# A change to a kernel

A Trainium2 kernel in raw Bass. Each change is traced through the code before it is run; then its result is given, and at the end why.

## The inputs

From the reference program:

~~~python
kernel_name = 'mk_seq_postln_d1_jaxref_r8_f21b35'
~~~

The reference program's inputs, by name, type and shape:

~~~text
L0_attn_x: float32 [8, 512, 128]
L0_attn_Wq: float32 [128, 128]
L0_attn_bq: float32 [128]
L0_attn_Wk: float32 [128, 128]
L0_attn_bk: float32 [128]
L0_attn_Wv: float32 [128, 128]
L0_attn_bv: float32 [128]
L0_attn_Wo: float32 [128, 128]
L0_attn_bo: float32 [128]
L0_ffn_wf: float32 [128, 128]
L0_ffn_uf: float32 [128, 128]
L0_ffn_bf: float32 [128]
L0_ffn_wi: float32 [128, 128]
L0_ffn_ui: float32 [128, 128]
L0_ffn_bi: float32 [128]
L0_ffn_wc: float32 [128, 128]
L0_ffn_uc: float32 [128, 128]
L0_ffn_bc: float32 [128]
L0_ffn_wo: float32 [128, 128]
L0_ffn_uo: float32 [128, 128]
L0_ffn_bo: float32 [128]
L0_ffn_in_c: float32 [128]
~~~

## The kernel

This version passes the check below.

~~~python
from contextlib import ExitStack
import concourse.bass as bass
from concourse import mybir
ALU = mybir.AluOpType
ACT = mybir.ActivationFunctionType
F32 = mybir.dt.float32
F32R = mybir.dt.float32r
T = 8
N = 512
D = 128
C = N // D
DZ = D + 1
H_TILES = 4
DVE_AHEAD, POOL_AHEAD, ACT_AHEAD = 2, 3, 5
WC = 2
UNITS = [(t, 0, C) for t in range(T - 1)] + [(T - 1, 0, C // 2), (T - 1, C // 2, C)]
DVE_NORM = [0, 1, 1, 0, 1, 0, 1, 1, 2]
LN_EPS = 1e-5
Z_EPS = 1e-6
WK_T, WQ_T = range(2)
WV, WO_T = range(2)
GATES = 3
BQ, BF, BI, BC, C0, BV = range(6)
COLS = 6
BK_ROW, BOUT_ROW = range(2)
HIGH, LOW, ONE = 0, 32, 64
WARM_UP = 8
def build(nc, x, xt, w_kq, w_vo_in, w_gate, w_out, rows, att_row, out):
    with ExitStack() as ctx:
        def sb(name, shape, dt=F32):
            return ctx.enter_context(nc.sbuf_tensor(name, shape, dt))
        def bank(name):
            return ctx.enter_context(nc.psum_tensor(name, [D, N], F32))
        def sem(name):
            return ctx.enter_context(nc.semaphore(name))
        x_rows = sb("x_rows", [D, T, C, D])
        x_cols = sb("x_cols", [D, T, C, D])
        wkq = sb("wkq", [D, 2 * D + COLS])
        wvo_in = sb("wvo_in", [D, 2, D])
        wgate = sb("wgate", [D, 2 * GATES, D])
        wout = sb("wout", [D, 2, D])
        col = wkq[:, 2 * D:]
        row = sb("row", [LOW + 1, 2, D])
        batt = sb("batt", [D, D])
        ident = sb("ident", [D, D])
        ones_r = sb("ones_r", [D, D], F32R)
        minus_half = sb("minus_half", [D, C])
        minus_one = sb("minus_one", [D, 1])
        half_b = sb("half_b", [D, 2])
        s0 = sb("s0", [D, 1])
        first_b = sb("first_b", [D, GATES])
        wgate_hi = sb("wgate_hi", [D, 2 * GATES, D], F32R)
        wgate_lo = sb("wgate_lo", [D, 2 * GATES, D], F32R)
        uo_half = sb("uo_half", [D, D])
        bv_wide = sb("bv_wide", [D, D])
        w_vo = sb("w_vo", [D, D])
        bias_z = sb("bias_z", [D, DZ])
        eps_z = sb("eps_z", [D, DZ])
        row_hi = sb("row_hi", [LOW + 1, 2, D], F32R)
        row_parts = sb("row_parts", [D, 2, D], F32R)
        table = sb("table", [D, 1])
        k_exp = sb("k_exp", [D, 2, C, D])
        k_rows = sb("k_rows", [D, 2, C, D])
        q_exp = sb("q_exp", [D, 2, N])
        q_relu = sb("q_relu", [D, 2, N])
        q_cols = sb("q_cols", [D, 2, C, D])
        k_pair = sb("k_pair", [D, 2, D])
        k_sum = sb("k_sum", [D, 2, D])
        xk = sb("xk", [D, 2, D])
        kvo = sb("kvo", [D, 2, DZ])
        z_inv = sb("z_inv", [D, 2, C])
        x1 = sb("x1", [D, T, C, D])
        stats = sb("stats", [D, 2 * T, C, 6])
        mean_var = sb("mean_var", [D, 2 * T, C, 2])
        var_eps = sb("var_eps", [D, 2 * T, C])
        rstd = sb("rstd", [D, 2 * T, C])
        shift = sb("shift", [D, T, C])
        x1_cols = sb("x1_cols", [D, T, C, D])
        x1_hi = sb("x1_hi", [D, 2, N], F32R)
        x1_lo = sb("x1_lo", [D, 2, N], F32R)
        th_f = sb("th_f", [D, N])
        th_i = sb("th_i", [D, N])
        th_c = sb("th_c", [D, N])
        keep = sb("keep", [D, N])
        new = sb("new", [D, N])
        s = sb("s", [D, 2, C, D])
        s_hi = sb("s_hi", [D, 2, N], F32R)
        s_lo = sb("s_lo", [D, 2, N], F32R)
        h_rows = sb("h_rows", [D, H_TILES, C, D])
        ps_k, ps_q = bank("ps_k"), bank("ps_q")
        ps_f, ps_i, ps_c = bank("ps_f"), bank("ps_i"), bank("ps_c")
        ps_x1 = bank("ps_x1")
        ps_ctx = ctx.enter_context(nc.psum_tensor("ps_ctx", [D, 2, N], F32))
        ctx_view = ps_ctx[:, :, 0:2 * DZ].rearrange("p b (c d) -> p b c d", d=DZ)
        small = ps_ctx[:, 1, 2 * DZ:3 * DZ]
        out_banks = [ps_k[:], ps_q[:], ps_ctx[:, 0, :], ps_ctx[:, 1, :], ps_x1[:], ps_f[:], ps_i[:], ps_c[:]]
        kq_in, vo_in, gate_in, out_in = sem("kq_in"), sem("vo_in"), sem("gate_in"), sem("out_in")
        row_in, batt_in = sem("row_in"), sem("batt_in")
        x_rows_in = [sem(f"x_rows_in{t}") for t in range(T)]
        x_cols_in = [sem(f"x_cols_in{t}") for t in range(T)]
        ident_ok, ones_ok, minus_one_ok, pool_c = sem("ident_ok"), sem("ones_ok"), sem("minus_one_ok"), sem("pool_c")
        vecs_ok, rows_ok, eps_z_ok, dve_c = sem("vecs_ok"), sem("rows_ok"), sem("eps_z_ok"), sem("dve_c")
        split_hi, split_lo = sem("split_hi"), sem("split_lo")
        setup_mm, bias_z_ok, w_vo_ok, first_b_ok = sem("setup_mm"), sem("bias_z_ok"), sem("w_vo_ok"), sem("first_b_ok")
        k_mm, k_exp_ok, k_ok = sem("k_mm"), sem("k_exp_ok"), sem("k_ok")
        q_mm, q_exp_ok, q_relu_ok, q_ok = sem("q_mm"), sem("q_exp_ok"), sem("q_relu_ok"), sem("q_ok")
        k_pair_ok, k_sum_ok, xk_mm, xk_ok = sem("k_pair_ok"), sem("k_sum_ok"), sem("xk_mm"), sem("xk_ok")
        kvo_mm, kvo_ok = sem("kvo_mm"), sem("kvo_ok")
        ctx_mm, z_ok, y_ok = sem("ctx_mm"), sem("z_ok"), sem("y_ok")
        y_small_ok = sem("y_small_ok")
        st_ok, agg_ok, var_ok, rstd_ok, x1_ok = sem("st_ok"), sem("agg_ok"), sem("var_ok"), sem("rstd_ok"), sem("x1_ok")
        shift_ok = sem("shift_ok")
        x1t_mm, x1c_ok, x1hi_ok, x1lo_ok = sem("x1t_mm"), sem("x1c_ok"), sem("x1hi_ok"), sem("x1lo_ok")
        f_mm, i_mm, c_mm = sem("f_mm"), sem("i_mm"), sem("c_mm")
        f_ok, i_ok, c_ok = sem("f_ok"), sem("i_ok"), sem("c_ok")
        keep_ok, new_ok, s_ok, shi_ok, slo_ok = sem("keep_ok"), sem("new_ok"), sem("s_ok"), sem("shi_ok"), sem("slo_ok")
        out_mm, h_ok, w_ok, y2_ok, stored = sem("out_mm"), sem("h_ok"), sem("w_ok"), sem("y2_ok"), sem("stored")
        y2_act_ok, wp_ok = sem("y2_act_ok"), sem("wp_ok")
        block = ctx.enter_context(nc.Block())
        def rows_of(dram, t):
            return dram[t].rearrange("(p c) d -> p c d", c=C)
        def act_norms(units):
            return sum(c1 - c0 - mine for (_, c0, c1), mine in zip(UNITS[:units], DVE_NORM))
        def periods():
            def inside(v):
                return v if 0 <= v < T else None
            for n in range(T + 2):
                yield inside(n + 1), inside(n), inside(n - 1), inside(n - 2)
        @block.sync
        def _(sp):
            sp.dma_start(x_cols[:, 0], xt[0]).then_inc(x_cols_in[0], 16)
            sp.dma_start(row[:], rows.partition_broadcast(LOW + 1)).then_inc(row_in, 16)
            sp.dma_start(wvo_in[:], w_vo_in).then_inc(vo_in, 16)
            sp.dma_start(x_rows[:, 0], rows_of(x, 0)).then_inc(x_rows_in[0], 16)
            sp.dma_start(batt[:], att_row.partition_broadcast(D)).then_inc(batt_in, 16)
            sp.dma_start(wgate[:], w_gate).then_inc(gate_in, 16)
            for t in range(1, T):
                sp.dma_start(x_cols[:, t], xt[t]).then_inc(x_cols_in[t], 16)
                sp.dma_start(x_rows[:, t], rows_of(x, t)).then_inc(x_rows_in[t], 16)
                if t == 1:
                    sp.dma_start(wout[:], w_out).then_inc(out_in, 16)
            for u, (t, c0, c1) in enumerate(UNITS):
                sp.wait_ge(y2_ok, sum(DVE_NORM[:u + 1]))
                sp.wait_ge(y2_act_ok, act_norms(u + 1))
                sp.dma_start(rows_of(out, t)[:, c0:c1], x1[:, t, c0:c1]).then_inc(stored, 16)
            sp.wait_ge(stored, 16 * len(UNITS))
        @block.gpsimd
        def _(pool):
            nc.gpsimd.memset(minus_one[:], -1.0).then_inc(minus_one_ok, 1)
            nc.gpsimd.memset(ident[:], 0.0).then_inc(pool_c, 1)
            nc.gpsimd.memset(minus_half[:], -0.5).then_inc(pool_c, 1)
            pool.wait_ge(pool_c, 2)
            nc.gpsimd.affine_select(out=ident[:], in_=ident[:], compare_op=ALU.not_equal, fill=1.0, base=0,
                                    pattern=[[-1, D]], channel_multiplier=1).then_inc(ident_ok, 1)
            def key_sums(a):
                pool.wait_ge(k_ok, a + 1)
                if a >= 1:
                    pool.wait_ge(k_sum_ok, a)
                nc.gpsimd.tensor_tensor(k_pair[:], k_rows[:, a % 2, 0:2], k_rows[:, a % 2, 2:4], ALU.add).then_inc(k_pair_ok, 1)
                pool.wait_ge(k_pair_ok, a + 1)
                if a >= 2:
                    pool.wait_ge(kvo_mm, a - 1)
                nc.gpsimd.tensor_tensor(k_sum[:, a % 2], k_pair[:, 0], k_pair[:, 1], ALU.add).then_inc(k_sum_ok, 1)
            def reciprocal_root(n, t, c0=0, c1=C):
                pool.wait_ge(var_ok, n + 1)
                nc.gpsimd.tensor_tensor(rstd[:, t, c0:c1], var_eps[:, t, c0:c1], minus_half[:, c0:c1],
                                        ALU.pow).then_inc(rstd_ok, 1)
            def second_residual(t):
                pool.wait_ge(h_ok, t + 1)
                nc.gpsimd.tensor_tensor(x1[:, t, WC:], x1[:, t, WC:], h_rows[:, t % H_TILES, WC:], ALU.add).then_inc(wp_ok, 1)
            key_sums(0)
            for k, a, b, t in periods():
                if t is not None and 1 <= t < T - 1:
                    pool.wait_ge(shi_ok, t)
                    nc.gpsimd.tensor_tensor(s_lo[:, (t - 1) % 2], s[:, (t - 1) % 2].rearrange("p c d -> p (c d)"),
                                            s_hi[:, (t - 1) % 2].bitcast(F32), ALU.subtract).then_inc(slo_ok, 1)
                if b is not None:
                    reciprocal_root(b, b)
                if k is not None:
                    key_sums(k)
            for t in range(POOL_AHEAD):
                second_residual(t)
            for u, (t, c0, c1) in enumerate(UNITS):
                reciprocal_root(T + u, T + t, c0, c1)
                if t + POOL_AHEAD < T:
                    second_residual(t + POOL_AHEAD)
        @block.tensor
        def _(pe):
            def warm_up():
                pe.wait_ge(ones_ok, 1)
                for _ in range(WARM_UP):
                    nc.tensor.matmul(ps_f[:], ones_r[:], ones_r[:].unsqueeze(1).to_broadcast([D, C, D]),
                                     start=True, stop=True)
            def keys(a):
                if a == 0:
                    pe.wait_ge(kq_in, 16)
                pe.wait_ge(x_cols_in[a], 16)
                if a >= 1:
                    pe.wait_ge(k_exp_ok, a)
                    pe.wait_ge(k_ok, a)
                for c in range(C):
                    nc.tensor.matmul(ps_k[:, c * D:(c + 1) * D], x_cols[:, a, c], wkq[:, WK_T * D:(WK_T + 1) * D],
                                     start=(c == 0), stop=False, skip_group_check=True)
                if a == 0:
                    pe.wait_ge(rows_ok, 1)
                nc.tensor.matmul(ps_k[:], ones_r[:], row_parts[:, BK_ROW].unsqueeze(1).to_broadcast([D, C, D]),
                                 start=False, stop=True, skip_group_check=True).then_inc(k_mm, 1)
            def queries(a):
                if a >= 1:
                    pe.wait_ge(q_relu_ok, a)
                nc.tensor.matmul(ps_q[:], wkq[:, WQ_T * D:(WQ_T + 1) * D], x_cols[:, a].rearrange("p c d -> p (c d)"),
                                 start=True, stop=True).then_inc(q_mm, 1)
            def keys_x(a):
                pe.wait_ge(x_rows_in[a], 16)
                pe.wait_ge(k_ok, a + 1)
                if a >= 1:
                    pe.wait_ge(y_small_ok, a)
                for c in range(C):
                    mm = nc.tensor.matmul(small[:, 0:D], x_rows[:, a, c], k_rows[:, a % 2, c],
                                          start=(c == 0), stop=(c == C - 1))
                mm.then_inc(xk_mm, 1)
            def key_values(a):
                if a == 0:
                    pe.wait_ge(bias_z_ok, 1)
                    pe.wait_ge(w_vo_ok, 1)
                pe.wait_ge(k_sum_ok, a + 1)
                pe.wait_ge(xk_ok, a + 1)
                nc.tensor.matmul(small[:], k_sum[:, a % 2], bias_z[:], start=True, stop=False, skip_group_check=True)
                nc.tensor.matmul(small[:, 0:D], xk[:, a % 2], w_vo[:], start=False, stop=True,
                                 skip_group_check=True).then_inc(kvo_mm, 1)
            def context(b):
                pe.wait_ge(q_ok, b + 1)
                pe.wait_ge(kvo_ok, b + 1)
                if b >= 1:
                    pe.wait_ge(y_ok, b)
                for c in range(C):
                    mm = nc.tensor.matmul(ctx_view[:, c // 2, c % 2], q_cols[:, b % 2, c], kvo[:, b % 2],
                                          start=True, stop=True, skip_group_check=True)
                mm.then_inc(ctx_mm, 1)
            def x1_turned(b):
                if b == 0:
                    pe.wait_ge(ident_ok, 1)
                pe.wait_ge(x1_ok, b + 1)
                if b >= 1:
                    pe.wait_ge(x1c_ok, b)
                for c in range(C):
                    mm = nc.tensor.transpose(ps_x1[:, c * D:(c + 1) * D], x1[:, b, c], ident[:])
                mm.then_inc(x1t_mm, 1)
            gates = [(ps_f, f_ok, f_mm), (ps_i, i_ok, i_mm), (ps_c, c_ok, c_mm)]
            def gate_x_high(g, t):
                ps, used, _ = gates[g]
                if t == 0:
                    pe.wait_ge(split_lo, 1)
                if t >= 1:
                    pe.wait_ge(used, t)
                pe.wait_ge(x1hi_ok, t + 1)
                nc.tensor.matmul(ps[:], wgate_hi[:, g], x1_hi[:, t % 2], start=True, stop=False)
                nc.tensor.matmul(ps[:], wgate_lo[:, g], x1_hi[:, t % 2], start=False, stop=False)
            def gate_x_low(g, t):
                ps, _, done = gates[g]
                pe.wait_ge(x1lo_ok, t + 1)
                mm = nc.tensor.matmul(ps[:], wgate_hi[:, g], x1_lo[:, t % 2], start=False, stop=(t == 0))
                if t == 0:
                    mm.then_inc(done, 1)
            def gate_s_high(g, t):
                ps, u, last = gates[g][0], GATES + g, (t - 1) % 2
                pe.wait_ge(shi_ok, t)
                nc.tensor.matmul(ps[:], wgate_hi[:, u], s_hi[:, last], start=False, stop=False)
                nc.tensor.matmul(ps[:], wgate_lo[:, u], s_hi[:, last], start=False, stop=False)
            def gate_s_low(g, t):
                ps, _, done = gates[g]
                pe.wait_ge(slo_ok, t)
                nc.tensor.matmul(ps[:], wgate_hi[:, GATES + g], s_lo[:, (t - 1) % 2], start=False, stop=True).then_inc(done, 1)
            def gate_s(g, t):
                if t >= 1:
                    gate_s_high(g, t)
                    gate_s_low(g, t)
            def out_x(t):
                ps = out_banks[t]
                if t == 0:
                    pe.wait_ge(out_in, 16)
                    pe.wait_ge(k_ok, T)
                if t < 3:
                    pe.wait_ge(x1c_ok, t + 1)
                if t == 1:
                    pe.wait_ge(q_relu_ok, T)
                if t == 2:
                    pe.wait_ge(y_ok, T)
                    pe.wait_ge(y_small_ok, T)
                if t == 4:
                    pe.wait_ge(x1c_ok, T)
                if t >= T - GATES:
                    pe.wait_ge([f_ok, i_ok, c_ok][t - (T - GATES)], T)
                for c in range(C):
                    nc.tensor.matmul(ps[:, c * D:(c + 1) * D], x1_cols[:, t, c], wout[:, 0],
                                     start=(c == 0), stop=False, skip_group_check=True)
                nc.tensor.matmul(ps, ones_r[:], row_parts[:, BOUT_ROW].unsqueeze(1).to_broadcast([D, C, D]),
                                 start=False, stop=False, skip_group_check=True)
            def out_s(t):
                if t == 0:
                    pe.wait_ge(s_ok, T)
                for c in range(C):
                    mm = nc.tensor.matmul(out_banks[t][:, c * D:(c + 1) * D], s[:, (T - 1) % 2, c], uo_half[:],
                                          start=False, stop=(c == C - 1), skip_group_check=True)
                mm.then_inc(out_mm, 1)
            def setup_attention():
                pe.wait_ge(vo_in, 16)
                nc.tensor.matmul(ps_i[:, 0:D], wvo_in[:, WV], wvo_in[:, WO_T], start=True, stop=True,
                                 skip_group_check=True).then_inc(setup_mm, 1)
                pe.wait_ge(vecs_ok, 1)
                nc.tensor.matmul(ps_x1[:, 0:D], bv_wide[:], wvo_in[:, WO_T], start=True, stop=True,
                                 skip_group_check=True).then_inc(setup_mm, 1)
            def setup_gates():
                pe.wait_ge(gate_in, 16)
                for g in range(GATES):
                    mm = nc.tensor.matmul(ps_c[:, g:g + 1], wgate[:, GATES + g], col[:, C0:C0 + 1],
                                          start=True, stop=True, skip_group_check=True)
                mm.then_inc(setup_mm, 1)
            warm_up()
            keys(0)
            queries(0)
            setup_attention()
            for k, a, b, t in periods():
                if a == 0:
                    keys_x(a)
                    keys(k)
                    key_values(a)
                    context(a)
                    queries(k)
                    continue
                if k is not None:
                    keys(k)
                    if a == 1:
                        keys_x(a)
                    queries(k)
                if a == T - 1:
                    out_x(0)
                if t == T - 2:
                    out_x(1)
                if t is not None and t >= T - 3:
                    for g in range(GATES):
                        gate_x_high(g, t)
                    for g in range(GATES):
                        gate_x_low(g, t)
                elif t is not None:
                    for g in range(GATES):
                        gate_x_high(g, t)
                        gate_x_low(g, t)
                if a is not None and a > 1:
                    keys_x(a)
                if t is not None and t >= T - 2:
                    gate_s_high(0, t)
                    gate_s_high(1, t)
                    gate_s_low(0, t)
                    gate_s_low(1, t)
                elif t is not None:
                    gate_s(0, t)
                if a is not None:
                    key_values(a)
                    if a == 1:
                        setup_gates()
                if t is not None:
                    if t < T - 2:
                        gate_s(1, t)
                    gate_s(2, t)
                if a is not None:
                    context(a)
                if t == T - 2:
                    out_x(2)
                if b is not None:
                    x1_turned(b)
            out_x(3)
            out_x(4)
            for t in range(T):
                if t >= 5:
                    out_x(t)
                out_s(t)
        @block.scalar
        def _(act):
            act.dma_start(wkq[:], w_kq).then_inc(kq_in, 16)
            act.wait_ge(minus_one_ok, 1)
            nc.scalar.activation(table[:], minus_one[:], ACT.Exp)
            def key_exp(a):
                act.wait_ge(k_mm, a + 1)
                nc.scalar.activation(k_exp[:, a % 2].rearrange("p c d -> p (c d)"), ps_k[:], ACT.Exp,
                                     bias=minus_one[:, 0:1]).then_inc(k_exp_ok, 1)
            def query_exp(a):
                act.wait_ge(q_mm, a + 1)
                nc.scalar.activation(q_exp[:, a % 2], ps_q[:], ACT.Exp, bias=col[:, BQ:BQ + 1]).then_inc(q_exp_ok, 1)
                nc.scalar.activation(q_relu[:, a % 2], ps_q[:], ACT.Relu, bias=col[:, BQ:BQ + 1]).then_inc(q_relu_ok, 1)
            def tanh(ps, done, t, made, out_tile, scale, bias, ok):
                act.wait_ge(done, t + 1)
                if t >= 1:
                    act.wait_ge(made, t)
                nc.scalar.activation(out_tile[:], ps[:], ACT.Tanh, bias=bias, scale=scale).then_inc(ok, 1)
            def normalise(u):
                t, c0, c1 = UNITS[u]
                for c in range(c0 + DVE_NORM[u], c1):
                    act.wait_ge(shift_ok, u + 1)
                    nc.scalar.activation(x1[:, t, c], x1[:, t, c], ACT.Identity, bias=shift[:, t, c:c + 1],
                                         scale=rstd[:, T + t, c:c + 1]).then_inc(y2_act_ok, 1)
            def xk_copy(a):
                act.wait_ge(xk_mm, a + 1)
                nc.scalar.activation(xk[:, a % 2], small[:, 0:D], ACT.Copy).then_inc(xk_ok, 1)
            def x1_high(b):
                act.wait_ge(x1t_mm, b + 1)
                nc.scalar.activation(x1_hi[:, b % 2], ps_x1[:], ACT.Copy).then_inc(x1hi_ok, 1)
            def x1_whole(b):
                act.wait_ge(x1lo_ok, b + 1)
                nc.scalar.activation(x1_cols[:, b].rearrange("p c d -> p (c d)"), ps_x1[:],
                                     ACT.Copy).then_inc(x1c_ok, 1)
            act.wait_ge(kq_in, 16)
            key_exp(0)
            query_exp(0)
            act.wait_ge(setup_mm, 1)
            nc.scalar.activation(w_vo[:], ps_i[:, 0:D], ACT.Copy).then_inc(w_vo_ok, 1)
            for k, a, b, t in periods():
                if a == 0:
                    xk_copy(a)
                if k is not None:
                    key_exp(k)
                if a == 1:
                    xk_copy(a)
                if t is not None and t >= 1:
                    act.wait_ge(s_ok, t)
                    nc.scalar.activation(s_hi[:, (t - 1) % 2], s[:, (t - 1) % 2].rearrange("p c d -> p (c d)"),
                                         ACT.Copy).then_inc(shi_ok, 1)
                if t is not None:
                    x1_whole(t)
                if k is not None:
                    query_exp(k)
                if a == 0:
                    act.wait_ge(gate_in, 16)
                    nc.scalar.activation(wgate_hi[:, 0:GATES], wgate[:, 0:GATES], ACT.Copy)
                    nc.scalar.activation(wgate_hi[:, GATES:2 * GATES], wgate[:, GATES:2 * GATES], ACT.Copy,
                                         scale=0.5).then_inc(split_hi, 1)
                if a is not None and a > 1:
                    xk_copy(a)
                if t is not None:
                    tanh(ps_f, f_mm, t, keep_ok, th_f, 0.5, half_b[:, 0:1] if t else first_b[:, 0:1], f_ok)
                    tanh(ps_i, i_mm, t, new_ok, th_i, 0.5, half_b[:, 1:2] if t else first_b[:, 1:2], i_ok)
                    tanh(ps_c, c_mm, t, new_ok, th_c, 1.0, col[:, BC:BC + 1] if t else first_b[:, 2:3], c_ok)
                if b is not None:
                    x1_high(b)
            for t in range(len(UNITS) + ACT_AHEAD):
                if t < T:
                    act.wait_ge(out_mm, t + 1)
                    if t >= H_TILES:
                        act.wait_ge(w_ok, t - H_TILES + 1)
                        act.wait_ge(wp_ok, t - H_TILES + 1)
                    nc.scalar.activation(h_rows[:, t % H_TILES].rearrange("p c d -> p (c d)"), out_banks[t],
                                         ACT.Tanh).then_inc(h_ok, 1)
                if t >= ACT_AHEAD:
                    normalise(t - ACT_AHEAD)
        @block.vector
        def _(dve):
            def setup():
                nc.vector.memset(ones_r[:].bitcast(F32), 1.0).then_inc(ones_ok, 1)
                nc.vector.memset(row_parts[:].bitcast(F32), 0.0).then_inc(dve_c, 1)
                nc.vector.memset(bias_z[:], 1.0).then_inc(dve_c, 1)
                nc.vector.memset(eps_z[:], Z_EPS).then_inc(dve_c, 1)
                dve.wait_ge(dve_c, 3)
                nc.vector.memset(row_parts[ONE:ONE + 1, BK_ROW].bitcast(F32), 1.0).then_inc(dve_c, 1)
                dve.wait_ge(dve_c, 4)
                dve.wait_ge(row_in, 16)
                nc.vector.tensor_copy(row_hi[LOW:LOW + 1], row[LOW:LOW + 1]).then_inc(dve_c, 1)
                nc.vector.tensor_copy(row_parts[HIGH:HIGH + 1], row[HIGH:HIGH + 1]).then_inc(dve_c, 1)
                dve.wait_ge(dve_c, 6)
                nc.vector.tensor_tensor(row_parts[LOW:LOW + 1], row[LOW:LOW + 1], row_hi[LOW:LOW + 1].bitcast(F32),
                                        ALU.subtract).then_inc(rows_ok, 1)
                dve.wait_ge(kq_in, 16)
                dve.wait_ge(ones_ok, 1)
                nc.vector.tensor_scalar(bv_wide[:], ones_r[:].bitcast(F32), col[:, BV:BV + 1], None,
                                        ALU.mult).then_inc(vecs_ok, 1)
                nc.vector.tensor_scalar(half_b[:], col[:, BF:BI + 1], 0.5, None, ALU.mult).then_inc(dve_c, 1)
                nc.vector.tensor_scalar(s0[:], col[:, C0:C0 + 1], 2.0, None, ALU.mult).then_inc(dve_c, 1)
                dve.wait_ge(batt_in, 16)
                nc.vector.tensor_scalar(eps_z[:, 0:D], batt[:], Z_EPS, None, ALU.mult).then_inc(eps_z_ok, 1)
            def setup_products():
                dve.wait_ge(setup_mm, 2)
                nc.vector.tensor_tensor(bias_z[:, 0:D], ps_x1[:, 0:D], batt[:], ALU.add).then_inc(bias_z_ok, 1)
            def first_biases():
                dve.wait_ge(setup_mm, 3)
                nc.vector.tensor_tensor(first_b[:], ps_c[:, 0:GATES], col[:, BF:BC + 1], ALU.add).then_inc(first_b_ok, 1)
                dve.wait_ge(first_b_ok, 1)
                nc.vector.tensor_scalar(first_b[:, 0:2], first_b[:, 0:2], 0.5, None, ALU.mult).then_inc(first_b_ok, 1)
            def split_low():
                dve.wait_ge(split_hi, 1)
                nc.vector.tensor_tensor(wgate_lo[:, 0:GATES], wgate[:, 0:GATES], wgate_hi[:, 0:GATES].bitcast(F32),
                                        ALU.subtract)
                g = slice(GATES, 2 * GATES)
                nc.vector.scalar_tensor_tensor(
                    wgate_lo[:, g].rearrange("p g d -> p (g d)"), wgate[:, g].rearrange("p g d -> p (g d)"), 0.5,
                    wgate_hi[:, g].rearrange("p g d -> p (g d)").bitcast(F32), ALU.mult, ALU.subtract).then_inc(split_lo, 1)
                dve.wait_ge(out_in, 16)
                nc.vector.tensor_scalar(uo_half[:], wout[:, 1], 0.5, None, ALU.mult).then_inc(dve_c, 1)
            def statistics(n, t, tile, c0=0, c1=C):
                for c in range(c0, c1):
                    st = nc.vector.bn_stats(stats[:, t, c], tile[:, c])
                st.then_inc(st_ok, 1)
            def moments(n, t, c0=0, c1=C):
                dve.wait_ge(st_ok, n + 1)
                for c in range(c0, c1):
                    ag = nc.vector.bn_aggr(mean_var[:, t, c], stats[:, t, c])
                ag.then_inc(agg_ok, 1)
            def variance(n, t, c0=0, c1=C):
                dve.wait_ge(agg_ok, n + 1)
                nc.vector.tensor_scalar(var_eps[:, t, c0:c1], mean_var[:, t, c0:c1, 1], LN_EPS, None,
                                        ALU.add).then_inc(var_ok, 1)
            def normalise(b):
                dve.wait_ge(rstd_ok, b + 1)
                for c in range(C):
                    ins = nc.vector.tensor_scalar(x1[:, b, c], x1[:, b, c], mean_var[:, b, c, 0:1], rstd[:, b, c:c + 1],
                                                  ALU.subtract, ALU.mult)
                ins.then_inc(x1_ok, 1)
            def reciprocal_z(b):
                dve.wait_ge(ctx_mm, b + 1)
                nc.vector.reciprocal(z_inv[:, b % 2].rearrange("p (b c) -> p b c", c=2),
                                     ctx_view[:, :, :, D]).then_inc(z_ok, 1)
            def residual(b, chunks, done):
                dve.wait_ge(z_ok, b + 1)
                for c in chunks:
                    ins = nc.vector.scalar_tensor_tensor(x1[:, b, c], ctx_view[:, c // 2, c % 2, 0:D],
                                                         z_inv[:, b % 2, c:c + 1], x_rows[:, b, c, 0:D], ALU.mult, ALU.add)
                ins.then_inc(done, 1)
            def x1_low(b):
                dve.wait_ge(x1hi_ok, b + 1)
                nc.vector.tensor_tensor(x1_lo[:, b % 2], ps_x1[:], x1_hi[:, b % 2].bitcast(F32),
                                        ALU.subtract).then_inc(x1lo_ok, 1)
            def key_max(a):
                dve.wait_ge(k_exp_ok, a + 1)
                nc.vector.scalar_tensor_tensor(k_rows[:, a % 2], k_exp[:, a % 2], 1.0,
                                               ps_k[:].rearrange("p (c d) -> p c d", d=D), ALU.min,
                                               ALU.max).then_inc(k_ok, 1)
            def query_sum(a):
                dve.wait_ge(q_exp_ok, a + 1)
                dve.wait_ge(q_relu_ok, a + 1)
                nc.vector.scalar_tensor_tensor(q_cols[:, a % 2].rearrange("p c d -> p (c d)"), q_exp[:, a % 2], 1.0,
                                               q_relu[:, a % 2], ALU.min, ALU.add).then_inc(q_ok, 1)
            def key_values(a):
                if a == 0:
                    dve.wait_ge(eps_z_ok, 1)
                dve.wait_ge(kvo_mm, a + 1)
                nc.vector.tensor_tensor(kvo[:, a % 2], small[:], eps_z[:], ALU.add).then_inc(kvo_ok, 1)
            setup()
            key_max(0)
            setup_products()
            query_sum(0)
            for k, a, b, t in periods():
                if a == 0:
                    key_values(a)
                    key_max(k)
                    continue
                if t == T - 1:
                    dve.wait_ge(shi_ok, t)
                    nc.vector.tensor_tensor(s_lo[:, (t - 1) % 2], s[:, (t - 1) % 2].rearrange("p c d -> p (c d)"),
                                            s_hi[:, (t - 1) % 2].bitcast(F32), ALU.subtract).then_inc(slo_ok, 1)
                if b is not None:
                    reciprocal_z(b)
                    residual(b, range(C // 2, C), y_small_ok)
                    residual(b, range(C // 2), y_ok)
                    dve.wait_ge(y_ok, b + 1)
                    dve.wait_ge(y_small_ok, b + 1)
                    statistics(b, b, x1[:, b])
                    moments(b, b)
                    variance(b, b)
                if a == 1:
                    query_sum(a)
                if k is not None:
                    key_max(k)
                    if a > 1:
                        query_sum(k)
                if a is not None:
                    key_values(a)
                if b is not None:
                    normalise(b)
                if a == 1:
                    split_low()
                    first_biases()
                    query_sum(k)
                if t is not None:
                    dve.wait_ge(f_ok, t + 1)
                    if t == 0:
                        nc.vector.tensor_scalar(keep[:], th_f[:], 1.0, s0[:, 0:1], ALU.add, ALU.mult).then_inc(keep_ok, 1)
                    else:
                        nc.vector.scalar_tensor_tensor(keep[:], th_f[:], 1.0, s[:, (t - 1) % 2].rearrange("p c d -> p (c d)"),
                                                       ALU.add, ALU.mult).then_inc(keep_ok, 1)
                    dve.wait_ge(i_ok, t + 1)
                    dve.wait_ge(c_ok, t + 1)
                    nc.vector.scalar_tensor_tensor(new[:], th_i[:], 1.0, th_c[:], ALU.add, ALU.mult).then_inc(new_ok, 1)
                    dve.wait_ge(keep_ok, t + 1)
                    dve.wait_ge(new_ok, t + 1)
                    nc.vector.scalar_tensor_tensor(s[:, t % 2].rearrange("p c d -> p (c d)"), keep[:], 0.5, new[:],
                                                   ALU.mult, ALU.add).then_inc(s_ok, 1)
                if b is not None:
                    x1_low(b)
            def second_residual(t):
                dve.wait_ge(h_ok, t + 1)
                nc.vector.tensor_tensor(x1[:, t, 0:WC], x1[:, t, 0:WC], h_rows[:, t % H_TILES, 0:WC], ALU.add).then_inc(w_ok, 1)
            def second_normalise(u):
                t, c0, c1 = UNITS[u]
                dve.wait_ge(rstd_ok, T + u + 1)
                if c1 - c0 > DVE_NORM[u]:
                    nc.vector.scalar_tensor_tensor(shift[:, t, c0:c1], mean_var[:, T + t, c0:c1, 0], -1.0,
                                                   rstd[:, T + t, c0:c1], ALU.mult, ALU.mult).then_inc(shift_ok, 1)
                for c in range(c0, c0 + DVE_NORM[u]):
                    nc.vector.tensor_scalar(x1[:, t, c], x1[:, t, c], mean_var[:, T + t, c, 0:1], rstd[:, T + t, c:c + 1],
                                            ALU.subtract, ALU.mult).then_inc(y2_ok, 1)
            def second_statistics(u):
                t, c0, c1 = UNITS[u]
                if c0 < WC:
                    dve.wait_ge(w_ok, t + 1)
                if c1 > WC:
                    dve.wait_ge(wp_ok, t + 1)
                statistics(T + u, T + t, x1[:, t], c0, c1)
            def second_moments(u):
                t, c0, c1 = UNITS[u]
                moments(T + u, T + t, c0, c1)
            def second_variance(u):
                t, c0, c1 = UNITS[u]
                variance(T + u, T + t, c0, c1)
            for t in range(DVE_AHEAD):
                second_residual(t)
            for t in range(T - 1):
                second_statistics(t)
                if t + DVE_AHEAD < T:
                    second_residual(t + DVE_AHEAD)
                second_moments(t)
                if t >= 1:
                    second_normalise(t - 1)
                second_variance(t)
            second_statistics(T - 1)
            second_moments(T - 1)
            second_statistics(T)
            second_variance(T - 1)
            second_moments(T)
            second_normalise(T - 2)
            second_variance(T)
            second_normalise(T - 1)
            second_normalise(T)
def kernel(**inputs):
    import numpy as np
    import concourse.bacc as bacc
    from concourse.bass_utils import run_bass_kernel_spmd
    i = {name.removeprefix("L0_"): np.asarray(a) for name, a in inputs.items()}
    x = np.ascontiguousarray(i["attn_x"])
    xt = np.ascontiguousarray(x.reshape(T, D, C, D).transpose(0, 3, 2, 1))
    def packed(*mats):
        return np.ascontiguousarray(np.stack(mats, axis=1))
    cols = packed(i["attn_bq"], i["ffn_bf"], i["ffn_bi"], i["ffn_bc"], i["ffn_in_c"], i["attn_bv"])
    arrays = {
        "x": x,
        "xt": xt,
        "w_kq": np.ascontiguousarray(np.concatenate([i["attn_Wk"].T, i["attn_Wq"].T, cols], axis=1)),
        "w_vo_in": packed(i["attn_Wv"], i["attn_Wo"].T),
        "w_gate": packed(*(i["ffn_" + n].T for n in ("wf", "wi", "wc", "uf", "ui", "uc"))),
        "w_out": packed(i["ffn_wo"].T, i["ffn_uo"].T),
        "rows": np.ascontiguousarray(np.stack([i["attn_bk"], i["ffn_bo"]])),
        "att_row": i["attn_bo"],
    }
    nc = bacc.Bacc("TRN2", target_bir_lowering=False, num_devices=1)
    aps = [nc.dram_tensor(n, a.shape, F32, kind="ExternalInput").ap() for n, a in arrays.items()]
    out = nc.dram_tensor("out", (T, N, D), F32, kind="ExternalOutput").ap()
    build(nc, *aps, out)
    return run_bass_kernel_spmd(nc, [arrays], core_ids=[0]).results[0]["out"]
~~~

## The check

Each version is built for the chip and then run in the instruction-level simulator with its race detector on. The run must end, and the outputs must be finite and agree with the reference within bounds. A version can fail by a data race, a semaphore race, a deadlock, NaN or inf, wrong values, a read of memory that it has not written, or a refusal by the build. The simulator fills memory that was never written with NaN and refuses most reads of bytes that still belong to an earlier tile.

## Change 1, to the kernel above

~~~diff
--- before.py
+++ after.py
@@ -14,7 +14,7 @@
 DVE_AHEAD, POOL_AHEAD, ACT_AHEAD = 2, 3, 5
 WC = 2
 UNITS = [(t, 0, C) for t in range(T - 1)] + [(T - 1, 0, C // 2), (T - 1, C // 2, C)]
-DVE_NORM = [0, 1, 1, 0, 1, 0, 1, 1, 2]
+DVE_NORM = [0, 1, 1, 0, 1, 0, 2, 2, 2]
 LN_EPS = 1e-5
 Z_EPS = 1e-6
 WK_T, WQ_T = range(2)
@@ -119,6 +119,8 @@
         block = ctx.enter_context(nc.Block())
         def rows_of(dram, t):
             return dram[t].rearrange("(p c) d -> p c d", c=C)
+        def halves(cut):
+            return [slice(0, N // 2), slice(N // 2, N)] if cut else [slice(0, N)]
         def act_norms(units):
             return sum(c1 - c0 - mine for (_, c0, c1), mine in zip(UNITS[:units], DVE_NORM))
         def periods():
@@ -166,7 +168,7 @@
                 nc.gpsimd.tensor_tensor(rstd[:, t, c0:c1], var_eps[:, t, c0:c1], minus_half[:, c0:c1],
                                         ALU.pow).then_inc(rstd_ok, 1)
             def second_residual(t):
-                pool.wait_ge(h_ok, t + 1)
+                pool.wait_ge(h_ok, t + 2)
                 nc.gpsimd.tensor_tensor(x1[:, t, WC:], x1[:, t, WC:], h_rows[:, t % H_TILES, WC:], ALU.add).then_inc(wp_ok, 1)
             key_sums(0)
             for k, a, b, t in periods():
@@ -240,10 +242,10 @@
             def x1_turned(b):
                 if b == 0:
                     pe.wait_ge(ident_ok, 1)
-                pe.wait_ge(x1_ok, b + 1)
                 if b >= 1:
                     pe.wait_ge(x1c_ok, b)
                 for c in range(C):
+                    pe.wait_ge(x1_ok, b * C + c + 1)
                     mm = nc.tensor.transpose(ps_x1[:, c * D:(c + 1) * D], x1[:, b, c], ident[:])
                 mm.then_inc(x1t_mm, 1)
             gates = [(ps_f, f_ok, f_mm), (ps_i, i_ok, i_mm), (ps_c, c_ok, c_mm)]
@@ -290,18 +292,20 @@
                 if t == 4:
                     pe.wait_ge(x1c_ok, T)
                 if t >= T - GATES:
-                    pe.wait_ge([f_ok, i_ok, c_ok][t - (T - GATES)], T)
+                    pe.wait_ge([f_ok, i_ok, c_ok][t - (T - GATES)], T + (t == T - 1))
                 for c in range(C):
                     nc.tensor.matmul(ps[:, c * D:(c + 1) * D], x1_cols[:, t, c], wout[:, 0],
                                      start=(c == 0), stop=False, skip_group_check=True)
                 nc.tensor.matmul(ps, ones_r[:], row_parts[:, BOUT_ROW].unsqueeze(1).to_broadcast([D, C, D]),
                                  start=False, stop=False, skip_group_check=True)
             def out_s(t):
-                if t == 0:
-                    pe.wait_ge(s_ok, T)
                 for c in range(C):
+                    if t == 0 and c in (0, C // 2):
+                        pe.wait_ge(s_ok, T if c == 0 else T + 1)
                     mm = nc.tensor.matmul(out_banks[t][:, c * D:(c + 1) * D], s[:, (T - 1) % 2, c], uo_half[:],
-                                          start=False, stop=(c == C - 1), skip_group_check=True)
+                                          start=False, stop=(c == C - 1 or c == C // 2 - 1), skip_group_check=True)
+                    if t == 0 and c == C // 2 - 1:
+                        mm.then_inc(out_mm, 1)
                 mm.then_inc(out_mm, 1)
             def setup_attention():
                 pe.wait_ge(vo_in, 16)
@@ -348,7 +352,7 @@
                         gate_x_low(g, t)
                 if a is not None and a > 1:
                     keys_x(a)
-                if t is not None and t >= T - 2:
+                if t == T - 2:
                     gate_s_high(0, t)
                     gate_s_high(1, t)
                     gate_s_low(0, t)
@@ -360,7 +364,7 @@
                     if a == 1:
                         setup_gates()
                 if t is not None:
-                    if t < T - 2:
+                    if t != T - 2:
                         gate_s(1, t)
                     gate_s(2, t)
                 if a is not None:
@@ -392,7 +396,8 @@
                 act.wait_ge(done, t + 1)
                 if t >= 1:
                     act.wait_ge(made, t)
-                nc.scalar.activation(out_tile[:], ps[:], ACT.Tanh, bias=bias, scale=scale).then_inc(ok, 1)
+                for part in halves(t == T - 1 and ps is ps_c):
+                    nc.scalar.activation(out_tile[:, part], ps[:, part], ACT.Tanh, bias=bias, scale=scale).then_inc(ok, 1)
             def normalise(u):
                 t, c0, c1 = UNITS[u]
                 for c in range(c0 + DVE_NORM[u], c1):
@@ -444,12 +449,13 @@
                     x1_high(b)
             for t in range(len(UNITS) + ACT_AHEAD):
                 if t < T:
-                    act.wait_ge(out_mm, t + 1)
                     if t >= H_TILES:
                         act.wait_ge(w_ok, t - H_TILES + 1)
                         act.wait_ge(wp_ok, t - H_TILES + 1)
-                    nc.scalar.activation(h_rows[:, t % H_TILES].rearrange("p c d -> p (c d)"), out_banks[t],
-                                         ACT.Tanh).then_inc(h_ok, 1)
+                    for h, part in enumerate(halves(t == 0)):
+                        act.wait_ge(out_mm, h + 1 if t == 0 else t + 2)
+                        nc.scalar.activation(h_rows[:, t % H_TILES].rearrange("p c d -> p (c d)")[:, part],
+                                             out_banks[t][:, part], ACT.Tanh).then_inc(h_ok, 1)
                 if t >= ACT_AHEAD:
                     normalise(t - ACT_AHEAD)
         @block.vector
@@ -510,9 +516,8 @@
             def normalise(b):
                 dve.wait_ge(rstd_ok, b + 1)
                 for c in range(C):
-                    ins = nc.vector.tensor_scalar(x1[:, b, c], x1[:, b, c], mean_var[:, b, c, 0:1], rstd[:, b, c:c + 1],
-                                                  ALU.subtract, ALU.mult)
-                ins.then_inc(x1_ok, 1)
+                    nc.vector.tensor_scalar(x1[:, b, c], x1[:, b, c], mean_var[:, b, c, 0:1], rstd[:, b, c:c + 1],
+                                            ALU.subtract, ALU.mult).then_inc(x1_ok, 1)
             def reciprocal_z(b):
                 dve.wait_ge(ctx_mm, b + 1)
                 nc.vector.reciprocal(z_inv[:, b % 2].rearrange("p (b c) -> p b c", c=2),
@@ -586,16 +591,20 @@
                         nc.vector.scalar_tensor_tensor(keep[:], th_f[:], 1.0, s[:, (t - 1) % 2].rearrange("p c d -> p (c d)"),
                                                        ALU.add, ALU.mult).then_inc(keep_ok, 1)
                     dve.wait_ge(i_ok, t + 1)
-                    dve.wait_ge(c_ok, t + 1)
-                    nc.vector.scalar_tensor_tensor(new[:], th_i[:], 1.0, th_c[:], ALU.add, ALU.mult).then_inc(new_ok, 1)
+                    parts = halves(t == T - 1)
+                    for h, part in enumerate(parts):
+                        dve.wait_ge(c_ok, t + 1 + h)
+                        nc.vector.scalar_tensor_tensor(new[:, part], th_i[:, part], 1.0, th_c[:, part],
+                                                       ALU.add, ALU.mult).then_inc(new_ok, 1)
                     dve.wait_ge(keep_ok, t + 1)
-                    dve.wait_ge(new_ok, t + 1)
-                    nc.vector.scalar_tensor_tensor(s[:, t % 2].rearrange("p c d -> p (c d)"), keep[:], 0.5, new[:],
-                                                   ALU.mult, ALU.add).then_inc(s_ok, 1)
+                    for h, part in enumerate(parts):
+                        dve.wait_ge(new_ok, t + 1 + h)
+                        nc.vector.scalar_tensor_tensor(s[:, t % 2].rearrange("p c d -> p (c d)")[:, part], keep[:, part], 0.5,
+                                                       new[:, part], ALU.mult, ALU.add).then_inc(s_ok, 1)
                 if b is not None:
                     x1_low(b)
             def second_residual(t):
-                dve.wait_ge(h_ok, t + 1)
+                dve.wait_ge(h_ok, t + 2 if t else 1)
                 nc.vector.tensor_tensor(x1[:, t, 0:WC], x1[:, t, 0:WC], h_rows[:, t % H_TILES, 0:WC], ALU.add).then_inc(w_ok, 1)
             def second_normalise(u):
                 t, c0, c1 = UNITS[u]
~~~

### Trace

1. Hunks in order.
- `DVE_NORM`: units 6 and 7 become 2; touches `y2_ok`, `y2_act_ok`, `shift_ok`.
- `halves(cut)`: columns 0:256 and 256:512, or 0:512.
- Pool `second_residual`: `h_ok` wait becomes t+2.
- `x1_turned`: one `x1_ok` wait per chunk; `ps_x1`, `x1`.
- `out_x`: the `c_ok` wait at t=7 becomes 9.
- `out_s`: `s_ok` waits 8 and 9, an extra `out_mm` increment after c=1 at t=0; bank `ps_k`.
- PE order: the interleaved `gate_s` form only at t=6.
- `tanh`: `ps_c` read in halves at t=7; `c_ok`.
- Output tanh: `out_banks[0]` read in halves; `out_mm`, `h_ok`.
- DVE `normalise`: `x1_ok` per chunk.
- DVE `new` and `s` in halves at t=7; `c_ok`, `new_ok`, `s_ok`.
- DVE `second_residual`: `h_ok` wait 1 at t=0, else t+2.

2. `DVE_NORM`. The units are (0..6, 0, 4), (7,0,2), (7,2,4). The ACT shares `c1 - c0 - mine` are 4,3,3,4,3,4,2,0,0. `shift_ok` increments only when `c1 - c0 > DVE_NORM[u]`, so for u=0..6, reaching 7. ACT `normalise(u)` waits `shift_ok >= u+1` inside the chunk loop. For u=6 the loop is range(2,4) and the wait is 7, which is reached. For u=7 it is range(2,2) and for u=8 range(4,4), both empty, so no wait for 8 is issued. The SP waits are computed from the same list: for u=8, `y2_ok` 9 and `y2_act_ok` 23, which equal the totals. Consistent.

3. `x1_ok`. Four increments per b, total 32. PE waits `b * C + c + 1`: b=0 gives 1..4, b=7 gives 29..32. Transpose c reads `x1[:, b, c]`, which is written by the increment it waits for. The later DVE writes go to other chunks of SBUF. The previous readers of `ps_x1` are covered by `pe.wait_ge(x1c_ok, b)`, still ahead of the loop; `x1_whole` itself waits on `x1lo_ok`. No other user of `x1_ok` exists.

4. PE gate order. At t=7 the sequence is now `gate_s(0,7)`, `gate_s(1,7)`, `gate_s(2,7)`. At t=6 it is the interleaved form followed by `gate_s(2,6)`. For t<6 nothing changes. Each gate gets high and low once. The waits `shi_ok >= 7` and `slo_ok >= 7` are met by ACT's `s_hi` copy after `s_ok >= 7` and DVE's `s_lo` at `t == T - 1`, neither of which depends on these matmuls.

5. `c_ok`, `new_ok`, `s_ok`. At t=7 the `ps_c` tanh increments to 8 and 9. DVE waits `c_ok >= 8` for half 0 and 9 for half 1, each reading its own half of `th_c`. `new_ok` goes to 8 and 9, waited as `t + 1 + h`. `s_ok` goes to 8 and 9. `out_x(7)` writes `ps_c` after `c_ok >= 9`, so both reads of the bank are finished. `out_x(5)` and `out_x(6)` wait `f_ok` and `i_ok` at 8, unchanged. In `out_s(0)`, chunks 0 and 1 of `s[:, 1]` are columns 0:256 and wait 8; chunks 2 and 3 wait 9. Later t follow those waits on the PE queue. These counts all match.

6. `out_mm` and `h_ok`. At t=0 `out_mm` becomes 1 after c=1 and 2 after c=3; at t≥1 it becomes t+2, ending at 9. ACT waits 1, 2, then t+2. `h_ok` is 1, 2, then t+2. With `WC = 2`, DVE reads chunks 0:2 of `h_rows[:, 0]` after `h_ok >= 1`, and Pool reads chunks 2:4 after `h_ok >= 2`. For t=7 both wait 9. The overwrite of slot `t % 4` keeps its `w_ok` and `wp_ok` waits. No count is short and no cycle appears.

7. The bank `out_banks[0]`. It is `ps_k[:]`, allocated as `[D, N]` fp32: 128 partitions, 512 × 4 = 2048 bytes, exactly one bank. The PE sequence in `out_s(0)` is:
- wait `s_ok >= 8`, matmul c=0 (columns 0:128), matmul c=1 (128:256) with `mm.then_inc(out_mm, 1)`;
- wait `s_ok >= 9`, matmul c=2 (256:384), matmul c=3 (384:512), increment.

ACT at t=0, h=0 runs `act.wait_ge(out_mm, h + 1 ...)` with value 1 and reads `out_banks[0][:, 0:256]` on all 128 partitions. The question is whether anything orders this read against matmuls c=2 and c=3. The read is not after them: it waits only for `out_mm >= 1`, which c=1 gives. They are not after the read either: their only wait is `s_ok >= 9`, incremented by DVE's second `s` write, which precedes DVE's `second_residual(0)` and its `h_ok` wait. PE waits on `h_ok` nowhere. ACT's earlier waits in that period (`s_ok >= 7`, `x1lo_ok`, `f_mm`, `i_mm`, `c_mm`, `keep_ok >= 7`, `new_ok >= 7`) say nothing of `out_s`. The two accesses are unordered.

8. Do disjoint columns save it? The Trainium skill's page "PSUM — Partial Sum Buffer" states that two engines on one bank and quadrant at the same time collide even when they touch different columns of the bank, that the hardware neither arbitrates nor stalls, and that PSUM must be guarded by bank and quadrant and not by address. A TensorE write against a ScalarE read is such a pair. Both accesses cover all four quadrants of `ps_k`. The timing makes an overlap likely as well: DVE's second `s` half finishes shortly after the first, so c=2 and c=3 run right behind c=1, as the ACT read of 256 columns starts. This is a PSUM bank conflict.

9. Remaining places. The extra `stop=True` at c=1 sets only the last-in-group flag, which the same page says acts like no flag; the bits set by `out_x(t)` remain and c=2, c=3 accumulate on their own columns. Whether the builder objects to a stop in mid-group the Trainium skill does not say; these calls carry `skip_group_check=True`. The halved `ps_c` reads are both on ACT, after `c_mm >= 8`, with DVE reading only SBUF `th_c`. The sliced operands are fp32 in SBUF or PSUM on engines that may use them. No allocation grows. `out_s(1)` writes `ps_q`, a different bank from the one ACT reads at h=1.

10. Weighing. All semaphore counts close, so neither a deadlock nor a semaphore race is expected, and the result is mathematically unchanged. The one open fault is ACT's read of the first half of `ps_k` after `out_mm >= 1`, unordered against the PE writes c=2 and c=3 into the same bank; the missing order holds on every schedule. The doubt is whether the detector tracks PSUM by bank or by byte, since the bytes are disjoint; the check lists a bank conflict among data races. The forecast is a data race on `ps_k` in the output phase at t=0.

Verdict before the run: it fails with a data race (chance of passing: 22 in 100).

### Result

The version failed with a data race.

~~~text
PsumBankConflict: PSUM bank conflict (core 0): Activation READ(ps_k) and the earlier PE WRITE(ps_k) both use PSUM bank 0, partitions 0-31, and nothing orders them: the earlier instruction is PE instruction #337 and engine Activation is only synchronized with PE instructions through #335.
Prior Instruction I-819 :  PE Matmult out=[dt.float32@ps_k_set+384:[[512, 128], [1, 128]]] in=[dt.float32@uo_half_set:[[128, 128], [1, 128]], dt.float32@s_set+896:[[1024, 128], [1, 128]]] start_tensor_calc=False stop_tensor_calc=True tile_size=(128, 128) tile_position=(0, 0)  update:S[out_mm]++1
Current Instruction I-1050 : ACT Activation wait:S[out_mm]>=1 out=[dt.float32@h_rows_set:[[2048, 128], [1, 256]]] in=[dt.float32@ps_k_set:[[512, 128], [1, 256]], 0, 1, 0] func=ActivationFunctionType.Tanh  update:S[h_ok]++1
~~~

## Trying a fix

Step 7 found it. `ps_k_set+384` with `S[out_mm]++1` is chunk c=3 of `out_s(0)`, PE #337; the ACT read of columns 0:256 has `wait:S[out_mm]>=1`, hence PE only through #335, chunk c=1. The repair tried here orders that read after c=3.

~~~diff
--- before.py
+++ after.py
@@ -454,5 +454,5 @@
                         act.wait_ge(wp_ok, t - H_TILES + 1)
                     for h, part in enumerate(halves(t == 0)):
-                        act.wait_ge(out_mm, h + 1 if t == 0 else t + 2)
+                        act.wait_ge(out_mm, t + 2)
                         nc.scalar.activation(h_rows[:, t % H_TILES].rearrange("p c d -> p (c d)")[:, part],
                                              out_banks[t][:, part], ACT.Tanh).then_inc(h_ok, 1)
~~~

At t=0 both tanh halves now wait for `out_mm` 2, given by the last matmul into `ps_k`; later waits stay at t+2, up to 9. The split `s`, `th_c` and `h_rows` remain, and `h_ok` still counts to 9. PE waits for nothing that this tanh produces, so no cycle forms. The remaining risk is an error hidden behind the first, such as the stop flag at c=1 or a count in the tail; steps 2 to 6 close those counts. Chance of passing: 91 in 100.

The patched version passed the check.

The pass confirms that the first tanh half, held until `out_mm` reaches 2, no longer conflicts on `ps_k`, and that the remaining counts close; the patched version was not run on a chip. The patch cures the fault. It gives up the overlap of that tanh with matmuls c=2 and c=3, and the increment after c=1 now releases no wait. Keeping that overlap would need chunks 2 and 3, with their `out_x(0)` matmuls, in a different bank from chunks 0 and 1. `out_banks` already gives each of the eight banks to an output tile, so such a version would need its own waits.

## Why change 1 failed

The deciding rule comes from the Trainium skill's "PSUM — Partial Sum Buffer": two engines must be kept apart by bank and quadrant, disjoint columns included. Before the change `out_mm` was incremented only after the last chunk, so ACT read a finished bank. A chip would be harmed too whenever the accesses overlap: that page reports a collision error and wrong data for the reader (not run).

The trace in hindsight. Steps 7 and 8 decided it, and both hold on the missing order and on the bank rule. One clause of step 10 is false: "the check lists a bank conflict among data races"; the printed check names a data race and never mentions a bank conflict, and only the result shows that this one is reported as a data race. The result settles step 10's doubt, since the detector reported disjoint columns by bank and partitions, and step 9's, since the build accepted the mid-group `stop=True`. Step 8's "The timing makes an overlap likely" was a guess; the message shows only the missing order. The semaphore counts of steps 2 to 6 recount correctly (9, 23, 7, 32, 9). The failing run stopped before the last of them, and the patched version, which keeps these totals, ran to the end.

To carry over. When a change lets one engine read or write part of a PSUM tile early, list every access of the other engines to the same bank and quadrant, reads included, and find the wait that puts each one before or after it. For a reader, start with the matmuls issued after the increment that it waits on. A split by columns inside one bank does not separate the two engines.
